# A change to a kernel

A Trainium2 kernel in Tile for eight cores. Each change is traced through the code before it is run; then its result is given, and at the end why.

## The inputs

From the reference program:

~~~python
kernel_name = 'mk_adaln_d1_jaxref_r4_48d38d'
~~~

The reference program's inputs, by name, type and shape, before any split over the cores:

~~~text
L0_attn_x: bfloat16 [4, 1024, 256]
L0_attn_w_qkv: bfloat16 [768, 256]
L0_attn_b_qkv: bfloat16 [768]
L0_attn_w_o: bfloat16 [256, 256]
L0_attn_b_o: bfloat16 [256]
L0_ffn_gate_weight: bfloat16 [32, 256]
L0_ffn_e_score_correction_bias: bfloat16 [32]
L0_ffn_experts_gate_up: bfloat16 [32, 256, 256]
L0_ffn_experts_down: bfloat16 [32, 256, 128]
L0_ffn_shared_gate_w: bfloat16 [256, 256]
L0_ffn_shared_up_w: bfloat16 [256, 256]
L0_ffn_shared_down_w: bfloat16 [256, 256]
L0_c: bfloat16 [4, 256]
L0_wmod: bfloat16 [256, 1536]
~~~

## The kernel

This version passes the check below.

~~~python
import concourse.tile as tile
from concourse import mybir, bass
AF = mybir.ActivationFunctionType
ALU = mybir.AluOpType
AX = mybir.AxisListType
BF = mybir.dt.bfloat16
F16 = mybir.dt.float16
F32 = mybir.dt.float32
F32R = mybir.dt.float32r
B8 = ("core_a", "core_b", "hbm")
def input_shard_spec():
    return {
        "L0_attn_x": (("core_a", "core_b"), None, None),
        "L0_attn_w_qkv": ("hbm", None),
        "L0_attn_b_qkv": ("hbm",),
        "L0_c": (("core_a", "core_b"), None),
    }
def kernel(tc, ins, outs):
    nc = tc.nc
    x_d = ins["L0_attn_x"]
    with (
        tc.sbuf_pool(name="cst", bufs=1) as cst,
        tc.sbuf_pool(name="wrk", bufs=2) as wrk,
        tc.psum_pool(name="psS", bufs=2) as psS,
        tc.psum_pool(name="psG", bufs=3) as psG,
        tc.psum_pool(name="psO", bufs=1) as psO,
        tc.tile_pool(name="drm", bufs=2, space=bass.MemoryType.DRAM) as drm,
    ):
        x_sb = wrk.tile([128, 8, 256], BF, name="x_sb", tag="xs", bufs=1)
        xv = x_d[0].rearrange("(t p) d -> p t d", p=128)
        nc.scalar.dma_start(out=x_sb[:, 0:4, :], in_=xv[:, 0:4, :])
        nc.sync.dma_start(out=x_sb[:, 4:8, :], in_=xv[:, 4:8, :])
        c_col = cst.tile([128, 2], BF, name="c_col")
        nc.scalar.dma_start(out=c_col[:], in_=ins["L0_c"][0].rearrange("(k p) -> p k", p=128))
        wmod = cst.tile([128, 2, 1536], BF, name="wmod")
        wmv = ins["L0_wmod"][:].rearrange("(k p) n -> p k n", p=128)
        nc.sync.dma_start(out=wmod[:, :, 0:512], in_=wmv[:, :, 0:512])
        wqT = cst.tile([128, 2, 384], BF, name="wqT")
        nc.sync.dma_start_transpose(wqT[:], ins["L0_attn_w_qkv"][:])
        b_all = cst.tile([128, 384], BF, name="b_all")
        nc.gpsimd.dma_start(out=b_all[:], in_=ins["L0_attn_b_qkv"][:].rearrange("(o n) -> o n", o=1).broadcast_to([128, 384]))
        nc.sync.dma_start(out=wmod[:, :, 512:1536], in_=wmv[:, :, 512:1536])
        bo_b = cst.tile([128, 256], BF, name="bo_b")
        nc.gpsimd.dma_start(out=bo_b[:], in_=ins["L0_attn_b_o"][:].rearrange("(o n) -> o n", o=1).broadcast_to([128, 256]))
        eb_b = cst.tile([128, 32], BF, name="eb_b")
        nc.gpsimd.dma_start(out=eb_b[:], in_=ins["L0_ffn_e_score_correction_bias"][:].rearrange("(o n) -> o n", o=1).broadcast_to([128, 32]))
        xo = cst.tile([128, 4, 256], BF, name="xo")
        pid = nc.gpsimd.partition_id()
        nc.gpsimd.dma_start(out=xo[:], in_=x_d[0, bass.ds((pid % 2) * 512, 512), :].rearrange("(k p) d -> p k d", p=128))
        woT = cst.tile([128, 2, 256], BF, name="woT")
        nc.sync.dma_start_transpose(woT[:], ins["L0_attn_w_o"][:])
        gtT = cst.tile([128, 2, 32], BF, name="gtT")
        nc.sync.dma_start_transpose(gtT[:], ins["L0_ffn_gate_weight"][:])
        guT = cst.tile([128, 2, 34 * 256], BF, name="guT")
        dnT = cst.tile([128, 34 * 256], BF, name="dnT")
        guf = ins["L0_ffn_experts_gate_up"][:].rearrange("e i h -> (e i) h")
        dnf = ins["L0_ffn_experts_down"][:].rearrange("e o i -> (e o) i")
        for e in range(2):
            nc.sync.dma_start_transpose(guT[:, :, (32 + e) * 256:(32 + e) * 256 + 128], ins["L0_ffn_shared_gate_w"][e * 128:(e + 1) * 128, :])
            nc.sync.dma_start_transpose(guT[:, :, (32 + e) * 256 + 128:(33 + e) * 256], ins["L0_ffn_shared_up_w"][e * 128:(e + 1) * 128, :])
        nc.sync.dma_start_transpose(dnT[:, 32 * 256:34 * 256].rearrange("p (a f) -> p a f", a=2), ins["L0_ffn_shared_down_w"][:])
        for q in range(4):
            nc.sync.dma_start_transpose(guT[:, :, q * 2048:(q + 1) * 2048], guf[q * 2048:(q + 1) * 2048, :])
            nc.sync.dma_start_transpose(dnT[:, q * 2048:(q + 1) * 2048].rearrange("p (a f) -> p a f", a=1), dnf[q * 2048:(q + 1) * 2048, :])
        ones = cst.tile([128, 512], BF, name="ones")
        idf = cst.tile([128, 128], F32, name="idf")
        wq = cst.tile([128, 2, 8, 32], F32R, name="wq")
        wk = cst.tile([128, 2, 8, 32], F32R, name="wk")
        wv = cst.tile([128, 2, 8, 16], BF, name="wv")
        E = cst.tile([128, 128], BF, name="E")
        onesf = cst.tile([128, 1], F32, name="onesf")
        eps = cst.tile([128, 1], F32, name="eps")
        tiny = cst.tile([128, 1], F32, name="tiny")
        mhalf = cst.tile([128, 1], F32, name="mhalf")
        OY = psO.tile([128, 512], F32, name="OY")
        Ov = OY[:, 0:136].rearrange("p (h r d) -> p h r d", h=2, r=4)
        Yv = OY[:, 256:512]
        br2 = cst.tile([1, 2, 8, 32], BF, name="br2")
        V = cst.tile([128, 8, 8, 17], F16, name="V")
        idb = cst.tile([128, 128], BF, name="idb")
        nidx = cst.tile([128, 32], F32, name="nidx")
        ec = cst.tile([128, 2], F32, name="ec")
        sc2 = cst.tile([128, 2, 2], BF, name="sc2")
        mcol = cst.tile([128, 8], F32, name="mcol")
        bcol = cst.tile([128, 5], F32, name="bcol")
        rmask = cst.tile([128, 1], F32, name="rmask")
        st = cst.tile([128, 8, 6], F32, name="st")
        mv = cst.tile([128, 8, 2], F32, name="mv")
        rstd = cst.tile([128, 8], F32, name="rstd")
        nmr = cst.tile([128, 8], F32, name="nmr")
        z = wrk.tile([128, 8, 256], F32, name="z", tag="big")
        E0 = wrk.tile([128, 4096], F32R, name="E0", tag="ev", bufs=1)
        hT = E0[:, 0:2048].rearrange("p (k n) -> p k n", k=2)
        early = [E0[:, 2048 + 512 * i:2560 + 512 * i].bitcast(F32) for i in range(4)]
        KT = cst.tile([128, 2, 1024], F32R, name="KT")
        QT = cst.tile([128, 2, 1024], F32R, name="QT")
        hq = hT.rearrange("p k (s b a) -> p k a b s", b=2, a=8)
        kmh0 = cst.tile([128, 2, 2], F32, name="kmh0")
        kmh1 = cst.tile([128, 2, 2], F32, name="kmh1")
        hT16 = wrk.tile([128, 2, 1024], F16, name="hT16", tag="big")
        def warm(n):
            wm = psG.tile([128, 512], F32, name="wm", tag="gu")
            for _ in range(n):
                nc.tensor.matmul(wm[:], lhsT=ones[:, 0:128], rhs=ones[:], start=True, stop=True)
        def mod_cols(g):
            pm = psG.tile([128, 512], F32, name="pm", tag="gu")
            for n in range(4):
                blk = 6 * g + n
                for k in range(2):
                    nc.tensor.matmul(pm[:, 2 * n:2 * n + 2], lhsT=wmod[:, k, blk * 128:(blk + 1) * 128], rhs=sc2[:, k, :], start=(k == 0), stop=(k == 1))
            yield
            mtmp = wrk.tile([128, 8], F32, name="mtmp")
            nc.vector.tensor_copy(mtmp[:], pm[:, :8])
            mt = mtmp[:].rearrange("p (n t) -> p n t", t=2)
            nc.vector.tensor_tensor(mcol[:, 4 * g:4 * g + 4], mt[:, :, 0], mt[:, :, 1], op=ALU.add)
            nc.vector.tensor_scalar(mcol[:, 4 * g + 2:4 * g + 4], mcol[:, 4 * g + 2:4 * g + 4], 1.0, None, op0=ALU.add)
        def bn(t):
            nc.vector.bn_stats(st[:, t, :], x_sb[:, t, :])
        def aggr(hf):
            for t in range(4 * hf, 4 * hf + 4):
                nc.vector.bn_aggr(mv[:, t, :], st[:, t, :])
            h4 = slice(4 * hf, 4 * hf + 4)
            nc.scalar.activation(rstd[:, h4], mv[:, h4, 1], AF.Ln, bias=eps[:])
            nc.scalar.activation(rstd[:, h4], rstd[:, h4], AF.Exp, scale=-0.5)
        def set_nmr(hf):
            h4 = slice(4 * hf, 4 * hf + 4)
            nc.vector.scalar_tensor_tensor(nmr[:, h4], in0=mv[:, h4, 0], scalar=-1.0, in1=rstd[:, h4], op0=ALU.mult, op1=ALU.mult)
        def set_z(t, eng):
            if eng == "a":
                nc.scalar.activation(z[:, t, :], x_sb[:, t, :], AF.Identity, scale=rstd[:, t:t + 1], bias=nmr[:, t:t + 1])
            else:
                nc.vector.tensor_scalar(z[:, t, :], x_sb[:, t, :], rstd[:, t:t + 1], nmr[:, t:t + 1], op0=ALU.mult, op1=ALU.add)
        def tr_z(hf):
            pz = psS.tile([128, 2, 512], F32, name="pz", tag="S")
            for i in range(4):
                for k in range(2):
                    nc.tensor.transpose(pz[:, k, i * 128:(i + 1) * 128], z[:, 4 * hf + i, k * 128:(k + 1) * 128], idf[:])
            return pz
        def set_hT(hf, pz):
            sl = slice(hf * 512, hf * 512 + 512)
            nc.scalar.activation(hT[:, 0, sl], pz[:, 0, :], AF.Identity, scale=mcol[:, 2:3], bias=mcol[:, 0:1])
            nc.vector.tensor_scalar(hT[:, 1, sl], pz[:, 1, :], mcol[:, 3:4], mcol[:, 1:2], op0=ALU.mult, op1=ALU.add)
            nc.gpsimd.tensor_copy(hT16[:, :, sl], hT[:, :, sl])
        def key_range(kmh):
            km = wrk.tile([128, 2], F32, name="km")
            nc.vector.tensor_tensor(km[:, 0:1], kmh[:, 0, 0:1], kmh[:, 0, 1:2], op=ALU.max)
            nc.vector.tensor_tensor(km[:, 1:2], kmh[:, 1, 0:1], kmh[:, 1, 1:2], op=ALU.min)
            nc.vector.tensor_tensor(km[:], km[:], km[:], op=ALU.mult)
            Ek = wrk.tile([128, 2, 128], BF, name="Ek")
            for i in range(2):
                nc.vector.tensor_scalar(Ek[:, i, :], E[:], km[:, i:i + 1], km[:, i:i + 1], op0=ALU.mult, op1=ALU.mult)
            return Ek
        def mm_k(qd, hf):
            pk = psG.tile([128, 512], F32, name="pk", tag="gu")
            for k in range(2):
                nc.tensor.matmul(pk[:], lhsT=wk[:, k, qd * 4:qd * 4 + 4, :], rhs=hT[:, k, hf * 512:hf * 512 + 512], start=(k == 0), stop=(k == 1))
            return pk
        def mm_q(qd, hf):
            pq = psG.tile([128, 512], F32, name="pq", tag="gu")
            for r2 in range(2):
                o = pq[:].rearrange("p (a b s) -> p a b s", a=4, b=2)[:, :, r2, :]
                for k in range(2):
                    nc.tensor.matmul(o, lhsT=wq[:, k, qd * 4:qd * 4 + 4, :], rhs=hq[:, k, hf * 4:hf * 4 + 4, r2, :], start=(k == 0), stop=(k == 1))
            return pq
        def q_act(hf, pq):
            q_sb, q2 = early[hf], early[2 + hf]
            nc.scalar.activation(q_sb, pq[:], AF.Identity, bias=bcol[:, 0:1])
            nc.scalar.activation(q2, q_sb, AF.Square)
            q4 = wrk.tile([128, 3, 512], BF, name="q4")
            nc.scalar.activation(q4[:, 2, :], q2, AF.Square)
            return q_sb, q4
        def q_split(q_sb, q4):
            nc.vector.scalar_tensor_tensor(q4[:, 0, :], in0=q_sb, scalar=0.0, in1=q4[:, 2, :], op0=ALU.is_gt, op1=ALU.mult)
            nc.gpsimd.tensor_tensor(q4[:, 1, :], q4[:, 2, :], q4[:, 0, :], op=ALU.subtract)
        def calc_c(hf, q4, Ek):
            pc = psG.tile([128, 512], F32, name="pc", tag="gu")
            for i in range(2):
                nc.tensor.matmul(pc[:], lhsT=Ek[:, i, :], rhs=q4[:, i, :], start=(i == 0), stop=(i == 1))
            c1 = early[2 + hf]
            nc.scalar.activation(c1, pc[:], AF.Ln, bias=tiny[:])
            nc.scalar.activation(c1, c1, AF.Exp, scale=0.25)
            return c1
        def set_QT(qd, hf, c1, q_sb):
            nc.vector.scalar_tensor_tensor(QT[:, qd, hf * 512:hf * 512 + 512], in0=c1, scalar=rmask[:], in1=q_sb, op0=ALU.mult, op1=ALU.add)
        def mm_v(g):
            pv = psG.tile([128, 4, 8, 16], F32, name="pv", tag="gu")
            for i in range(4):
                t = 4 * g + i
                for k in range(2):
                    nc.tensor.matmul(pv[:, i], lhsT=hT16[:, k, t * 128:(t + 1) * 128], rhs=wv[:, k, :, :], start=(k == 0), stop=(k == 1))
            return pv
        bva = b_all[:].rearrange("p (h c) -> p h c", c=48)
        bv4 = bva[:, :, 32:48].rearrange("p (o h) c -> p o h c", o=1).broadcast_to([128, 4, 8, 16])
        def set_V(g, pv):
            nc.vector.tensor_tensor(V[:, 4 * g:4 * g + 4, :, 0:16], pv[:], bv4, op=ALU.add)
        wqv = wqT[:].rearrange("p k (h c) -> p k h c", c=48)
        brv = b_all[0:1].rearrange("o (h c) -> o h c", c=48)
        with tc.manual_schedule(engines={mybir.EngineType.PE, mybir.EngineType.Activation, mybir.EngineType.DVE}):
            nc.vector.memset(ones[:], 1.0)
            warm(22)
            nc.vector.memset(idf[:], 0.0)
            nc.gpsimd.affine_select(out=idf[:], in_=idf[:], pattern=[[-1, 128]], compare_op=ALU.not_equal, fill=1.0, base=0, channel_multiplier=1)
            nc.vector.memset(E[:], 0.0)
            nc.gpsimd.memset(wk[:].bitcast(F32), 0.0)
            nc.gpsimd.memset(wq[:].bitcast(F32), 0.0)
            nc.gpsimd.memset(br2[:], 0.0)
            nc.gpsimd.memset(br2[:, 1, :, 16:17], -1.0)
            for t_, v_ in ((onesf, 1.0), (eps, 1e-5), (tiny, 1e-19), (mhalf, -0.5)):
                nc.vector.memset(t_[:], v_)
            for i in range(4):
                nc.vector.memset(E[32 * i:32 * i + 16, 32 * i + 16:32 * i + 17], 1.0)
            nc.vector.memset(OY[:], 0.0)
            nc.scalar.preload_act_table_set("natural_log_exp_and_others")
            for k in range(2):
                nc.gpsimd.tensor_copy(wk[:, k, :, 0:16], wqv[:, k, :, 16:32])
            for k in range(2):
                nc.gpsimd.tensor_scalar(wq[:, k, :, 0:16], wqv[:, k, :, 0:16], 0.25, 0.0, op0=ALU.mult, op1=ALU.add)
            nc.gpsimd.tensor_scalar(br2[:, 0, :, 0:16], brv[:, :, 0:16], 0.25, 0.0, op0=ALU.mult, op1=ALU.add)
            nc.gpsimd.tensor_copy(br2[:, 1, :, 0:16], brv[:, :, 16:32])
            for k in range(2):
                nc.gpsimd.tensor_copy(wv[:, k, :, :], wqv[:, k, :, 32:48])
            nc.scalar.activation(ec[:], c_col[:], AF.Exp, scale=-1.0)
            bn(0)
            bn(1)
            nc.vector.tensor_scalar(ec[:], ec[:], 1.0, None, op0=ALU.add)
            bn(2)
            nc.vector.reciprocal(ec[:], ec[:])
            bn(3)
            aggr(0)
            nc.vector.tensor_tensor(ec[:], ec[:], c_col[:], op=ALU.mult)
            bn(4)
            nc.vector.tensor_copy(sc2[:, :, 0], ec[:])
            set_nmr(0)
            nc.vector.tensor_tensor(sc2[:, :, 1], ec[:], sc2[:, :, 0], op=ALU.subtract)
            mc = mod_cols(0)
            next(mc)
            set_z(0, "a")
            set_z(1, "v")
            bn(5)
            set_z(2, "a")
            set_z(3, "v")
            pz0 = tr_z(0)
            bn(6)
            bn(7)
            aggr(1)
            for _ in mc:
                pass
            set_nmr(1)
            pb = psG.tile([128, 512], F32, name="pb", tag="gu")
            for n in range(4):
                qk, qd = n // 2, n % 2
                nc.tensor.matmul(pb[:, n:n + 1], lhsT=br2[:, qk, qd * 4:qd * 4 + 4, :], rhs=ones[0:1, 0:1], start=True, stop=True)
            nc.tensor.matmul(pb[:, 4:5], lhsT=E[:], rhs=ones[:, 0:1], start=True, stop=True)
            set_z(4, "a")
            set_z(5, "v")
            set_z(6, "a")
            set_z(7, "v")
            set_hT(0, pz0)
            pz1 = tr_z(1)
            nc.vector.tensor_copy(bcol[:], pb[:, :5])
            nc.vector.tensor_scalar(rmask[:], bcol[:, 4:5], 1.0 / 16, None, op0=ALU.mult)
            set_hT(1, pz1)
            pks = [mm_k(0, 0)]
            nc.scalar.activation(KT[:, 0, 0:512], pks[0][:], AF.Identity, bias=bcol[:, 2:3])
            pks.append(mm_k(0, 1))
            nc.scalar.activation(KT[:, 0, 512:1024], pks[1][:], AF.Identity, bias=bcol[:, 2:3])
            pq0 = mm_q(0, 0)
            q0 = q_act(0, pq0)
            for hf in range(2):
                sl = slice(hf * 512, hf * 512 + 512)
                nc.vector.tensor_reduce(kmh0[:, 0, hf:hf + 1], KT[:, 0, sl], axis=AX.X, op=ALU.max)
                nc.vector.tensor_reduce(kmh0[:, 1, hf:hf + 1], KT[:, 0, sl], axis=AX.X, op=ALU.min)
                if hf == 0:
                    pq1 = mm_q(0, 1)
            warm(2)
            q_split(*q0)
            Ek0 = key_range(kmh0)
            c1 = calc_c(0, q0[1], Ek0)
            set_QT(0, 0, c1, q0[0])
            pv0 = mm_v(0)
            q1 = q_act(1, pq1)
            set_V(0, pv0)
            nc.gpsimd.memset(V[:, :, :, 16:17], 1.0)
            pv1 = mm_v(1)
            set_V(1, pv1)
            q_split(*q1)
            c1 = calc_c(1, q1[1], Ek0)
            set_QT(0, 1, c1, q1[0])
        nc.gpsimd.tensor_copy(idb[:], idf[:])
        nc.gpsimd.iota(nidx[:], pattern=[[-1, 32]], base=0, channel_multiplier=0, allow_small_or_imprecise_dtypes=True)
        nc.gpsimd.tensor_scalar(nidx[:], nidx[:], 1e-30, 0.0, op0=ALU.mult, op1=ALU.add)
        KTs = cst.tile([128, 2, 1024], F32R, name="KTs")
        QTs = cst.tile([128, 2, 1024], F32R, name="QTs")
        def prep():
            mc = mod_cols(1)
            next(mc)
            yield
            for _ in mc:
                pass
            gtr = cst.tile([128, 2, 32], F32R, name="gtr")
            nc.gpsimd.tensor_copy(gtr[:], gtT[:])
            scb = wrk.tile([128, 2, 2, 128], BF, name="scb", bufs=1)
            for k in range(2):
                for j in range(2):
                    nc.gpsimd.tensor_scalar(scb[:, k, j, :], ones[:, 0:128], sc2[:, k, j:j + 1], 0.0, op0=ALU.mult, op1=ALU.add)
            yield
            gab = []
            for n, off in ((0, 512), (1, 1280)):
                pg = psG.tile([128, 512], F32, name="pg", tag="gu")
                for k in range(2):
                    for j in range(2):
                        nc.tensor.matmul(pg[:, :256], lhsT=scb[:, k, j, :], rhs=wmod[:, k, off:off + 256], start=(k + j == 0), stop=(k + j == 2))
                yield
                gr = wrk.tile([128, 256], F32, name="gr", bufs=1)
                nc.vector.tensor_copy(gr[:], pg[:, :256])
                sg = wrk.tile([128, 256], F32, name="sg", bufs=1)
                nc.vector.tensor_scalar(sg[:], gr[:], 0.0, 2.0, op0=ALU.is_ge, op1=ALU.mult)
                ab = wrk.tile([128, 256], F32, name="ab", bufs=1)
                nc.vector.tensor_scalar(ab[:], gr[:], -1.0, 0.25, op0=ALU.mult, op1=ALU.max)
                yield
                nc.vector.tensor_tensor(ab[:], ab[:], gr[:], op=ALU.max)
                gt = cst.tile([128, 256], F32, name=f"g{n}")
                nc.vector.scalar_tensor_tensor(gt[:], in0=sg[:], scalar=-1.0, in1=ab[:], op0=ALU.add, op1=ALU.mult)
                gab.append(gt)
                yield
            wo2 = cst.tile([128, 2, 256], F32R, name="wo2")
            for k in range(2):
                nc.gpsimd.tensor_tensor(wo2[:, k, :], woT[:, k, :], gab[0][:], op=ALU.mult)
            gabo = wrk.tile([128, 256], F32, name="gabo", bufs=1)
            nc.gpsimd.tensor_tensor(gabo[:], gab[0][:], bo_b[:], op=ALU.mult)
            for k in range(4):
                nc.gpsimd.tensor_tensor(xb[:, k, :], xo[:, k, :], gabo[:], op=ALU.add)
            sml.update(gtr=gtr, gb=gab[1], wo2=wo2)
        def prep_q1():
            for hf in range(2):
                sl = slice(hf * 512, hf * 512 + 512)
                pk = mm_k(1, hf)
                yield
                nc.vector.tensor_scalar(KT[:, 1, sl], pk[:], bcol[:, 3:4], None, op0=ALU.add)
                yield
                nc.vector.tensor_reduce(kmh1[:, 0, hf:hf + 1], KT[:, 1, sl], axis=AX.X, op=ALU.max)
                yield
                nc.vector.tensor_reduce(kmh1[:, 1, hf:hf + 1], KT[:, 1, sl], axis=AX.X, op=ALU.min)
            qs = []
            for hf in range(2):
                pq = mm_q(1, hf)
                yield
                q_sb, q2 = early[hf], early[2 + hf]
                nc.vector.tensor_scalar(q_sb, pq[:], bcol[:, 1:2], None, op0=ALU.add)
                yield
                nc.gpsimd.tensor_tensor(q2, q_sb, q_sb, op=ALU.mult)
                q4 = wrk.tile([128, 3, 512], BF, name="q4")
                nc.gpsimd.tensor_tensor(q4[:, 2, :], q2, q2, op=ALU.mult)
                qs.append((q_sb, q4))
            yield
            Ek1 = key_range(kmh1)
            yield
            yield
            for q in qs:
                q_split(*q)
                yield
            yield
            for hf, (q_sb, q4) in enumerate(qs):
                c1 = calc_c(hf, q4, Ek1)
                yield
                set_QT(1, hf, c1, q_sb)
            swap(1)
        def swap(qd):
            for T, Ts in ((KT, KTs), (QT, QTs)):
                for g in range(2):
                    nc.sync.dma_start(out=Ts[64 * g:64 * g + 64, qd, :].bitcast(F32), in_=T[64 - 64 * g:128 - 64 * g, qd, :].bitcast(F32))
        sml = {}
        xb = cst.tile([128, 4, 256], F32, name="xb")
        mine = cst.tile([128, 4, 256], BF, name="mine")
        den = cst.tile([128, 4, 2, 8], F32, name="den")
        x1s = cst.tile([128, 4, 256], F32, name="x1s")
        def out_proj(p, a):
            pa = psG.tile([128, 512], F32, name="pa", tag="gu")
            for h in range(2):
                nc.tensor.transpose(pa[:, h * 128:(h + 1) * 128], a[:, h].rearrange("p r d -> p (r d)"), idf[:])
            aT = wrk.tile([128, 2, 2, 64], F32R, name="aT")
            nc.vector.tensor_copy(aT[:].rearrange("p b h s -> p h b s"), pa[:, :256].rearrange("p (h b s) -> p h b s", h=2, b=2))
            po = psG.tile([128, 512], F32, name="po", tag="gu")
            for r2 in range(2):
                nc.tensor.matmul(po[:, :256], lhsT=aT[:, r2].rearrange("p h s -> p (h s)"), rhs=sml["wo2"][:, r2, :], start=(r2 == 0), stop=(r2 == 1))
            nc.vector.tensor_tensor(x1s[:, p, :], po[:, :256], xb[:, p, :], op=ALU.add)
        def S_emit(u):
            p, hf = u // 8, u // 4 % 2
            qd = p // 2
            S = [psS.tile([128, 1024], F32, name="S", tag="S") for _ in range(2)]
            Ps = []
            sl = slice(hf * 512, hf * 512 + 512)
            for g in range(2):
                t = 2 * (u % 4) + g
                for h in range(2):
                    if p == 0 or g == 0:
                        b, K, Q = 64 * (p % 2) + 32 * h, KT, QT
                    else:
                        b, K, Q = 64 * (1 - p % 2) + 32 * h, KTs, QTs
                    nc.tensor.matmul(S[g][:, h * 512:h * 512 + 512], lhsT=K[b:b + 32, qd, t * 128:(t + 1) * 128], rhs=Q[b:b + 32, qd, sl], start=True, stop=True)
            for g in range(2):
                P = wrk.tile([128, 2, 512], BF, name="P", bufs=4)
                nc.scalar.activation(P[:].rearrange("p a b -> p (a b)"), S[g][:], AF.Exp)
                Ps.append(P)
            return Ps
        def AV_emit(u, Ps):
            p = u // 8
            for g in range(2):
                t = 2 * (u % 4) + g
                for h in range(2):
                    for r in range(4):
                        nc.tensor.matmul(Ov[:, h, r, :], lhsT=Ps[g][:, h, r * 128:(r + 1) * 128], rhs=V[:, t, 2 * p + h, :],
                                         start=False, stop=(t == 7), skip_group_check=True)
        avals = {}
        def half_end(p, hf):
            if hf == 0:
                avals[p] = wrk.tile([128, 2, 8, 16], F32, name="a")
            a = avals[p]
            oc = wrk.tile([128, 2, 4, 17], F32, name="oc")
            nc.vector.tensor_copy(oc[:], Ov)
            nc.vector.memset(OY[:, 0:136], 0.0)
            nc.gpsimd.tensor_copy(den[:, p, hf, :].rearrange("p (h r) -> p h r", h=2), oc[:, :, :, 16])
            rec = wrk.tile([128, 2, 4], F32, name="rec")
            nc.vector.reciprocal(rec[:], oc[:, :, :, 16])
            for h in range(2):
                nc.vector.tensor_tensor(a[:, h, 4 * hf:4 * hf + 4, :], oc[:, h, :, 0:16],
                                        rec[:, h].rearrange("p (r o) -> p r o", o=1).broadcast_to([128, 4, 16]), op=ALU.mult)
        chunk = {}
        def chain(p):
            a = avals[p]
            yield "S"
            pa = psG.tile([128, 512], F32, name="pa", tag="gu")
            for h in range(2):
                nc.tensor.transpose(pa[:, h * 128:(h + 1) * 128], a[:, h].rearrange("p r d -> p (r d)"), idf[:])
            yield "W"
            aT = wrk.tile([128, 2, 2, 64], F32R, name="aT")
            nc.vector.tensor_copy(aT[:].rearrange("p b h s -> p h b s"), pa[:, :256].rearrange("p (h b s) -> p h b s", h=2, b=2))
            yield "S"
            x1 = x1s[:, p, :]
            po = psG.tile([128, 512], F32, name="po", tag="gu")
            for r2 in range(2):
                nc.tensor.matmul(po[:, :256], lhsT=aT[:, r2].rearrange("p h s -> p (h s)"), rhs=sml["wo2"][:, r2, :], start=(r2 == 0), stop=(r2 == 1))
            yield "W"
            nc.vector.tensor_tensor(x1, po[:, :256], xb[:, p, :], op=ALU.add)
            yield
            s6 = wrk.tile([128, 6], F32, name="s6")
            nc.vector.bn_stats(s6[:], x1)
            yield
            m2 = wrk.tile([128, 2], F32, name="m2")
            nc.vector.bn_aggr(m2[:], s6[:])
            yield
            ve = wrk.tile([128, 1], F32, name="ve")
            nc.vector.tensor_scalar(ve[:], m2[:, 1:2], 1e-5, None, op0=ALU.add)
            rs = wrk.tile([128, 1], F32, name="rs")
            nc.gpsimd.tensor_tensor(rs[:], ve[:], mhalf[:], op=ALU.pow)
            yield "W"
            z2 = wrk.tile([128, 256], F32, name="z2")
            nc.vector.tensor_scalar(z2[:], x1, m2[:, 0:1], rs[:], op0=ALU.subtract, op1=ALU.mult)
            yield "S"
            pz2 = psG.tile([128, 512], F32, name="pz2", tag="gu")
            h2r = wrk.tile([128, 2, 128], F32R, name="h2r")
            h2 = wrk.tile([128, 2, 128], BF, name="h2")
            for k in range(2):
                nc.tensor.transpose(pz2[:, k * 128:(k + 1) * 128], z2[:, k * 128:(k + 1) * 128], idf[:])
            yield "W"
            for k in range(2):
                nc.vector.tensor_scalar(h2r[:, k, :], pz2[:, k * 128:(k + 1) * 128], mcol[:, 6 + k:7 + k], mcol[:, 4 + k:5 + k], op0=ALU.mult, op1=ALU.add)
            nc.gpsimd.tensor_copy(h2[:], h2r[:])
            chunk[p] = dict(h2=h2)
            yield "S"
            pr = psG.tile([128, 512], F32, name="pr", tag="gu")
            for k in range(2):
                nc.tensor.matmul(pr[:, :32], lhsT=h2r[:, k, :], rhs=sml["gtr"][:, k, :], start=(k == 0), stop=(k == 1))
            sc = wrk.tile([128, 32], F32, name="sc")
            nc.scalar.activation(sc[:], pr[:, :32], AF.Exp, scale=-1.0)
            queue.extend((p, n) for n in range(17))
            yield "S"
            nc.vector.tensor_scalar(sc[:], sc[:], 1.0, None, op0=ALU.add)
            yield
            nc.vector.reciprocal(sc[:], sc[:])
            yield
            sf = wrk.tile([128, 32], F32, name="sf")
            nc.vector.tensor_tensor(sf[:], sc[:], eb_b[:], op=ALU.add)
            yield
            gs = wrk.tile([128, 8], F32, name="gs")
            nc.vector.tensor_reduce(gs[:], sf[:].rearrange("p (g e) -> p g e", e=4), axis=AX.X, op=ALU.max)
            yield
            m8 = wrk.tile([128, 8], F32, name="m8")
            nc.vector.max(m8[:], gs[:])
            yield
            gm = wrk.tile([128, 8], F32, name="gm")
            nc.vector.tensor_scalar(gm[:], gs[:], m8[:, 3:4], None, op0=ALU.is_ge)
            yield
            nc.vector.tensor_tensor(sf[:].rearrange("p (g e) -> p g e", e=4), sf[:].rearrange("p (g e) -> p g e", e=4),
                                    gm[:].rearrange("p (g o) -> p g o", o=1).broadcast_to([128, 8, 4]), op=ALU.mult)
            yield
            nc.vector.tensor_tensor(sf[:], sf[:], nidx[:], op=ALU.add)
            yield
            m8b = wrk.tile([128, 8], F32, name="m8b")
            nc.vector.max(m8b[:], sf[:])
            yield
            wsum = wrk.tile([128, 1], F32, name="wsum")
            w = wrk.tile([128, 32], F32, name="w")
            nc.vector.scalar_tensor_tensor(w[:], in0=sf[:], scalar=m8b[:, 5:6], in1=sc[:], op0=ALU.is_ge, op1=ALU.mult, accum_out=wsum[:])
            yield
            nc.vector.tensor_scalar(wsum[:], wsum[:], 1e-20, None, op0=ALU.add)
            yield
            nc.vector.reciprocal(wsum[:], wsum[:])
            yield
            cmb = wrk.tile([128, 32], BF, name="cmb")
            nc.vector.tensor_scalar(cmb[:], w[:], wsum[:], 1.25, op0=ALU.mult, op1=ALU.mult)
            yield "S"
            pt = psG.tile([128, 1024], BF, name="pt", tag="gu")
            nc.tensor.transpose(pt[:32, :128], cmb[:], idb[:])
            yield "W"
            cT = wrk.tile([32, 128], BF, name="cT")
            nc.vector.tensor_copy(cT[:], pt[:32, :128])
            cb = cbs[p % 2]
            if p < 3:
                cd = drm.tile([32, 128], BF, name="cd")
                nc.sync.dma_start(out=cd[:], in_=cT[:])
                for g in range(2):
                    nc.sync.dma_start(out=cb[:, 16 * g:16 * g + 16, :], in_=cd[16 * g:16 * g + 16, :].rearrange("(o e) t -> o e t", o=1).broadcast_to([128, 16, 128]))
                timers.append([p, 6.5])
            else:
                yield "S"
                for g in range(8):
                    pcb = psG.tile([128, 4, 128], F32, name="pcb", tag="gu")
                    for e in range(4):
                        nc.tensor.matmul(pcb[:, e, :], lhsT=idb[0:32, 4 * g + e:4 * g + e + 1].broadcast_to([32, 128]), rhs=cT[:], start=True, stop=True)
                    nc.scalar.activation(cb[:, 4 * g:4 * g + 4, :], pcb[:], AF.Identity)
                    if g == 3:
                        yield "S"
            if p == 3:
                chunk[p]["cb"] = cb
        cbs = [wrk.tile([128, 32, 128], BF, name=f"cb{i}", tag="big") for i in range(2)]
        queue = []
        half = []
        pend = []
        chains = []
        stuck = [None]
        timers = []
        def drip(n=1):
            for _ in range(n):
                if not chains or stuck[0] == "S":
                    return
                stuck[0] = next(chains[0], "E")
                if stuck[0] == "E":
                    chains.pop(0)
                    stuck[0] = None
        def hop():
            if stuck[0] == "S":
                stuck[0] = None
                drip()
        def pair(p, n):
            j = ([16] + list(range(16)))[n]
            h2 = chunk[p]["h2"]
            G = psG.tile([128, 2, 2, 128], F32, name="G", tag="gu")
            for gu in range(2):
                for e in range(2):
                    for k in range(2):
                        o = (2 * j + e) * 256 + gu * 128
                        nc.tensor.matmul(G[:, gu, e, :], lhsT=guT[:, k, o:o + 128], rhs=h2[:, k, :], start=(k == 0), stop=(k == 1))
            th = wrk.tile([128, 256], BF, name="th", bufs=3)
            g2 = G[:, 0].rearrange("p e t -> p (e t)")
            nc.scalar.activation(th[:], g2, AF.Tanh, scale=0.5)
            w1 = wrk.tile([128, 256], BF, name="w1", bufs=3)
            nc.vector.scalar_tensor_tensor(w1[:], in0=th[:], scalar=1.0, in1=g2, op0=ALU.add, op1=ALU.mult)
            half.append((p, n, j, G, w1))
        def second():
            p, n, j, G, w1 = half.pop(0)
            u2 = G[:, 1].rearrange("p e t -> p (e t)")
            w2 = wrk.tile([128, 256], BF, name="w2", bufs=12)
            nc.vector.tensor_tensor(w2[:], w1[:], u2, op=ALU.mult)
            hand(p, n, j, w2[:])
        def hand(p, n, j, w2):
            hc = wrk.tile([128, 256], BF, name="hc", bufs=6)
            if j < 16:
                cb = cbs[p % 2]
                weigh.append(lambda: nc.gpsimd.tensor_tensor(hc[:], w2, cb[:, 2 * j:2 * j + 2, :].rearrange("p e t -> p (e t)"), op=ALU.mult))
            else:
                weigh.append(lambda: nc.gpsimd.tensor_scalar(hc[:], w2, 0.5, 0.0, op0=ALU.mult, op1=ALU.add))
            pend.append([p, n, j, hc, 0])
        weigh = []
        def weights(most=2):
            k = 0
            for q in pend:
                if q[4] == 0 and weigh and (q[1] == 0 or "cb" in chunk[q[0]]) and k < most:
                    weigh.pop(0)()
                    q[4] = 1
                    k += 1
                elif q[4] == 0:
                    break
                else:
                    q[4] += 1
        def down():
            p, n, j, hc, _ = pend.pop(0)
            for e in range(2):
                nc.tensor.matmul(Yv, lhsT=hc[:, e * 128:(e + 1) * 128], rhs=dnT[:, (2 * j + e) * 256:(2 * j + e + 1) * 256], start=False, stop=(n == 16 and e == 1), skip_group_check=True)
            if n == 16:
                yg = wrk.tile([128, 256], F32, name="yg")
                nc.vector.tensor_tensor(yg[:], Yv, sml["gb"][:], op=ALU.mult)
                if p < 3:
                    nc.vector.memset(Yv, 0.0)
                nc.gpsimd.tensor_tensor(mine[:, p, :], yg[:], x1s[:, p, :], op=ALU.add)
        def downs(most, age=4):
            for _ in range(most):
                if pend and pend[0][4] >= age and pend[0][1] < 16:
                    down()
        def last_down():
            if pend and pend[0][4] >= 3 and pend[0][1] == 16:
                down()
                return True
        def moe_step(dt):
            for t in timers:
                t[1] -= dt
            while timers and timers[0][1] <= 0:
                p, _ = timers.pop(0)
                chunk[p]["cb"] = True
            if queue and len(pend) + len(half) < 12 and all("cb" in chunk[q] for q in {v[0] for v in pend + half} - {queue[0][0]}):
                pair(*queue.pop(0))
            if len(half) > 1 or (half and not queue):
                second()
            weights()
        def quad_step():
            for t in timers:
                t[1] -= 1.6
            while timers and timers[0][1] <= 0:
                p, _ = timers.pop(0)
                chunk[p]["cb"] = True
            if queue and len(weigh) < 6 and len(pend) < 11 and all("cb" in chunk[q] for q in {v[0] for v in pend} - {queue[0][0]}):
                take = [queue.pop(0)]
                if take[0][1] > 0 and queue and queue[0][0] == take[0][0]:
                    take.append(queue.pop(0))
                p = take[0][0]
                h2 = chunk[p]["h2"]
                js = [([16] + list(range(16)))[n] for _, n in take]
                ex = [2 * j + e for j in js for e in range(2)]
                w = 128 * len(ex)
                G = psS.tile([128, 2, 512], F32, name="G4", tag="S")
                for gu in range(2):
                    for i, e in enumerate(ex):
                        for k in range(2):
                            o = e * 256 + gu * 128
                            nc.tensor.matmul(G[:, gu, i * 128:(i + 1) * 128], lhsT=guT[:, k, o:o + 128], rhs=h2[:, k, :], start=(k == 0), stop=(k == 1))
                tw = wrk.tile([128, 2, 512], BF, name="tw", tag="P", bufs=4)
                th, w1 = tw[:, 0], tw[:, 1]
                nc.scalar.activation(th[:, :w], G[:, 0, :w], AF.Tanh, scale=0.5)
                nc.vector.scalar_tensor_tensor(w1[:, :w], in0=th[:, :w], scalar=1.0, in1=G[:, 0, :w], op0=ALU.add, op1=ALU.mult)
                drip(1)
                w2 = wide[len(wide_used) % 4]
                wide_used.append(0)
                nc.vector.tensor_tensor(w2[:, :w], w1[:, :w], G[:, 1, :w], op=ALU.mult)
                for (_, n), j in zip(take, js):
                    i = 256 * take.index((p, n))
                    hand(p, n, j, w2[:, i:i + 256])
            weights(4)
        pr0 = prep()
        pr1 = prep_q1()
        swap(0)
        with tc.manual_schedule(engines={mybir.EngineType.PE, mybir.EngineType.Activation, mybir.EngineType.DVE}):
            Ps = {0: S_emit(0)}
            for u in range(32):
                if u + 1 < 32:
                    Ps[u + 1] = S_emit(u + 1)
                end = last_down()
                if end:
                    moe_step(1.3)
                    moe_step(1.3)
                drip(2)
                AV_emit(u, Ps.pop(u))
                if u < 15:
                    for _ in range(2):
                        next(pr1, None)
                if u % 4 == 3:
                    half_end(u // 8, u // 4 % 2)
                hop()
                drip(5)
                if not end:
                    moe_step(1.3)
                    moe_step(1.3)
                downs(3)
                if u < 7:
                    next(pr0, None)
                    next(pr0, None)
                if u % 8 == 7:
                    chains.append(chain(u // 8))
                hop()
            while half:
                second()
            wt = wrk.tile([128, 4, 512], BF, name="wt", tag="xs", bufs=1)
            wide = [wt[:, i] for i in range(4)]
            wide_used = []
            while chains or queue or pend:
                last_down()
                drip(6)
                quad_step()
                downs(4, 3)
                hop()
        every = wrk.tile([128, 4, 8, 256], BF, name="every", tag="ev", bufs=1)
        ov = outs[0][:].rearrange("b s d -> (b s) d").rearrange("(r k p) f -> p k r f", r=8, k=4)
        with tc.collective(replica_groups=[list(range(8))], shared_outs=[every[:]], sems=4) as cc:
            for k in range(4):
                cc.remote_dma_broadcast_einops(every[:, k], mine[:, k], remote_sem=cc.sems[k], repeat="R p f -> S p R f")
            for k in range(4):
                cc.wait_inc(cc.sems[k], 16, acquire=[every[:, k]])
        for k in range(4):
            nc.sync.dma_start(out=ov[:, k], in_=every[:, k])
~~~

## The check

Each version is built for the chip and then run in the instruction-level simulator with its race detector on. The run must end, and the outputs must be finite and agree with the reference within bounds. A version can fail by a data race, a semaphore race, a deadlock, NaN or inf, wrong values, a read of memory that it has not written, or a refusal by the build. The simulator fills memory that was never written with NaN and refuses most reads of bytes that still belong to an earlier tile. Tile gives a tile its slot at its first write; tiles of one tag take their slots in the order in which the code first writes them, while other ready work may be reordered; a deadlock over slots is found when the kernel is built. The race detector takes semaphore waits and drains, with what follows from them, as order. Queue order serves between TensorE's matmuls and transposes, except in the row-tile case below; on another engine it does not order a compute instruction's write after an earlier compute instruction's read, whatever the distance. It also counts as data races, when nothing orders them, two engines on one PSUM bank and 32-partition quadrant, reads included; two matmuls from different row tiles of one tiling mode into one bank and quadrant; and two Pool instructions in which different Q7 cores both read or both write the same 16 partitions, the cores being counted from each operand's start partition. A wait on an engine's compute instruction covers its earlier compute instructions. Most reads of SBUF or PSUM bytes last written under another tensor's name are refused, padding included.

## Change 1, to the kernel above

~~~diff
--- before.py
+++ after.py
@@ -7,6 +7,8 @@
 F16 = mybir.dt.float16
 F32 = mybir.dt.float32
 F32R = mybir.dt.float32r
+DEN_LO = 8.7e-27
+DEN_HI = 2.5e30
 B8 = ("core_a", "core_b", "hbm")
 def input_shard_spec():
     return {
@@ -426,7 +428,7 @@
                 nc.vector.tensor_tensor(a[:, h, 4 * hf:4 * hf + 4, :], oc[:, h, :, 0:16],
                                         rec[:, h].rearrange("p (r o) -> p r o", o=1).broadcast_to([128, 4, 16]), op=ALU.mult)
         chunk = {}
-        def chain(p):
+        def chain(p, redo=False):
             a = avals[p]
             yield "S"
             pa = psG.tile([128, 512], F32, name="pa", tag="gu")
@@ -459,21 +461,23 @@
             yield "S"
             pz2 = psG.tile([128, 512], F32, name="pz2", tag="gu")
             h2r = wrk.tile([128, 2, 128], F32R, name="h2r")
-            h2 = wrk.tile([128, 2, 128], BF, name="h2")
+            h2 = chunk[p]["h2"] if redo else wrk.tile([128, 2, 128], BF, name="h2")
             for k in range(2):
                 nc.tensor.transpose(pz2[:, k * 128:(k + 1) * 128], z2[:, k * 128:(k + 1) * 128], idf[:])
             yield "W"
             for k in range(2):
                 nc.vector.tensor_scalar(h2r[:, k, :], pz2[:, k * 128:(k + 1) * 128], mcol[:, 6 + k:7 + k], mcol[:, 4 + k:5 + k], op0=ALU.mult, op1=ALU.add)
             nc.gpsimd.tensor_copy(h2[:], h2r[:])
-            chunk[p] = dict(h2=h2)
+            if not redo:
+                chunk[p] = dict(h2=h2)
             yield "S"
             pr = psG.tile([128, 512], F32, name="pr", tag="gu")
             for k in range(2):
                 nc.tensor.matmul(pr[:, :32], lhsT=h2r[:, k, :], rhs=sml["gtr"][:, k, :], start=(k == 0), stop=(k == 1))
             sc = wrk.tile([128, 32], F32, name="sc")
             nc.scalar.activation(sc[:], pr[:, :32], AF.Exp, scale=-1.0)
-            queue.extend((p, n) for n in range(17))
+            if not redo:
+                queue.extend((p, n) for n in range(17))
             yield "S"
             nc.vector.tensor_scalar(sc[:], sc[:], 1.0, None, op0=ALU.add)
             yield
@@ -516,7 +520,7 @@
             cT = wrk.tile([32, 128], BF, name="cT")
             nc.vector.tensor_copy(cT[:], pt[:32, :128])
             cb = cbs[p % 2]
-            if p < 3:
+            if p < 3 and not redo:
                 cd = drm.tile([32, 128], BF, name="cd")
                 nc.sync.dma_start(out=cd[:], in_=cT[:])
                 for g in range(2):
@@ -531,7 +535,7 @@
                     nc.scalar.activation(cb[:, 4 * g:4 * g + 4, :], pcb[:], AF.Identity)
                     if g == 3:
                         yield "S"
-            if p == 3:
+            if p == 3 and not redo:
                 chunk[p]["cb"] = cb
         cbs = [wrk.tile([128, 32, 128], BF, name=f"cb{i}", tag="big") for i in range(2)]
         queue = []
@@ -580,7 +584,7 @@
                 weigh.append(lambda: nc.gpsimd.tensor_tensor(hc[:], w2, cb[:, 2 * j:2 * j + 2, :].rearrange("p e t -> p (e t)"), op=ALU.mult))
             else:
                 weigh.append(lambda: nc.gpsimd.tensor_scalar(hc[:], w2, 0.5, 0.0, op0=ALU.mult, op1=ALU.add))
-            pend.append([p, n, j, hc, 0])
+            pend.append([p, n, j, hc, 0, w2])
         weigh = []
         def weights(most=2):
             k = 0
@@ -594,15 +598,105 @@
                 else:
                     q[4] += 1
         def down():
-            p, n, j, hc, _ = pend.pop(0)
+            p, n, j, hc, _, _ = pend.pop(0)
             for e in range(2):
                 nc.tensor.matmul(Yv, lhsT=hc[:, e * 128:(e + 1) * 128], rhs=dnT[:, (2 * j + e) * 256:(2 * j + e + 1) * 256], start=False, stop=(n == 16 and e == 1), skip_group_check=True)
             if n == 16:
-                yg = wrk.tile([128, 256], F32, name="yg")
-                nc.vector.tensor_tensor(yg[:], Yv, sml["gb"][:], op=ALU.mult)
-                if p < 3:
-                    nc.vector.memset(Yv, 0.0)
-                nc.gpsimd.tensor_tensor(mine[:, p, :], yg[:], x1s[:, p, :], op=ALU.add)
+                finish(p)
+        def finish(p):
+            yg = wrk.tile([128, 256], F32, name="yg")
+            nc.vector.tensor_tensor(yg[:], Yv, sml["gb"][:], op=ALU.mult)
+            if p < 3:
+                nc.vector.memset(Yv, 0.0)
+            nc.gpsimd.tensor_tensor(mine[:, p, :], yg[:], x1s[:, p, :], op=ALU.add)
+            done.add(p)
+        done = set()
+        def check_den():
+            ok = wrk.tile([128, 64], F32, name="ok", bufs=1)
+            dv = den[:].rearrange("p a b c -> p (a b c)")
+            nc.vector.tensor_scalar(ok[:], dv, DEN_LO, None, op0=ALU.is_ge)
+            cnt = wrk.tile([128, 1], F32, name="cnt", bufs=1)
+            nc.vector.scalar_tensor_tensor(ok[:], in0=dv, scalar=DEN_HI, in1=ok[:], op0=ALU.is_le, op1=ALU.mult, accum_out=cnt[:])
+            yield
+            pn = psG.tile([128, 512], F32, name="pn", tag="gu")
+            nc.tensor.matmul(pn[0:1, 0:1], lhsT=cnt[:], rhs=onesf[:], start=True, stop=True)
+            yield
+            nc.vector.tensor_scalar(bad[:], pn[0:1, 0:1], -1.0, 8192.0, op0=ALU.mult, op1=ALU.add)
+        bad = cst.tile([1, 1], mybir.dt.int32, name="bad")
+        def exact_attention(p):
+            qd = p // 2
+            a = wrk.tile([128, 2, 8, 16], F32, name="a")
+            avals[p] = a
+            for h in range(2):
+                b = 64 * (p % 2) + 32 * h
+                for r in range(8):
+                    S = psS.tile([128, 1024], F32, name="Sx", tag="S")
+                    for n in range(2):
+                        nc.tensor.matmul(S[:, n * 512:n * 512 + 512], lhsT=QT[b:b + 16, qd, r * 128:(r + 1) * 128],
+                                         rhs=KT[b:b + 16, qd, n * 512:n * 512 + 512], start=True, stop=True)
+                    mx = wrk.tile([128, 1], F32, name="mx")
+                    nc.vector.tensor_reduce(mx[:], S[:], axis=AX.X, op=ALU.max)
+                    nc.vector.tensor_scalar(mx[:], mx[:], -1.0, None, op0=ALU.mult)
+                    P = wrk.tile([128, 1024], BF, name="Px", tag="P", bufs=4)
+                    nc.scalar.activation(P[:], S[:], AF.Exp, bias=mx[:])
+                    pT = psG.tile([128, 1024], BF, name="pT", tag="gu")
+                    for t in range(8):
+                        nc.tensor.transpose(pT[:, t * 128:(t + 1) * 128], P[:, t * 128:(t + 1) * 128], idb[:])
+                    PT = wrk.tile([128, 1024], BF, name="PTx", tag="P", bufs=4)
+                    nc.vector.tensor_copy(PT[:], pT[:])
+                    po = psG.tile([128, 512], F32, name="pox", tag="gu")
+                    for t in range(8):
+                        nc.tensor.matmul(po[:, 0:17], lhsT=PT[:, t * 128:(t + 1) * 128], rhs=V[:, t, 2 * p + h, :], start=(t == 0), stop=(t == 7))
+                    rx = wrk.tile([128, 1], F32, name="rx")
+                    nc.vector.reciprocal(rx[:], po[:, 16:17])
+                    nc.vector.tensor_scalar(a[:, h, r, :], po[:, 0:16], rx[:], None, op0=ALU.mult)
+        def redo_pair(p, n, w2, hc):
+            j = ([16] + list(range(16)))[n]
+            h2 = chunk[p]["h2"]
+            G = psG.tile([128, 2, 2, 128], F32, name="G", tag="gu")
+            for gu in range(2):
+                for e in range(2):
+                    for k in range(2):
+                        o = (2 * j + e) * 256 + gu * 128
+                        nc.tensor.matmul(G[:, gu, e, :], lhsT=guT[:, k, o:o + 128], rhs=h2[:, k, :], start=(k == 0), stop=(k == 1))
+            tw = wrk.tile([128, 2, 512], BF, name="tw", tag="P", bufs=4)
+            th, w1 = tw[:, 0, 0:256], tw[:, 1, 0:256]
+            g2, u2 = (G[:, i].rearrange("p e t -> p (e t)") for i in range(2))
+            nc.scalar.activation(th, g2, AF.Tanh, scale=0.5)
+            nc.vector.scalar_tensor_tensor(w1, in0=th, scalar=1.0, in1=g2, op0=ALU.add, op1=ALU.mult)
+            if w2 is None:
+                w2 = tw[:, 0, 256:512]
+            nc.vector.tensor_tensor(w2, w1, u2, op=ALU.mult)
+            if hc is None:
+                hc = tw[:, 1, 256:512]
+            elif hc is False:
+                return
+            if j < 16:
+                nc.gpsimd.tensor_tensor(hc, w2, cbs[p % 2][:, 2 * j:2 * j + 2, :].rearrange("p e t -> p (e t)"), op=ALU.mult)
+            else:
+                nc.gpsimd.tensor_scalar(hc, w2, 0.5, 0.0, op0=ALU.mult, op1=ALU.add)
+            return hc
+        def redo():
+            assert not half and not chains
+            nc.vector.memset(Yv, 0.0)
+            current = min(set(range(4)) - done)
+            for p in range(4):
+                exact_attention(p)
+                for _ in chain(p, True):
+                    pass
+                flying = {v[1]: v for v in pend if v[0] == p}
+                for n in range(17):
+                    if n in flying:
+                        v = flying[n]
+                        redo_pair(p, n, v[5], v[3][:] if v[4] else False)
+                    elif (p, n) not in queue:
+                        assert p <= current
+                        j = ([16] + list(range(16)))[n]
+                        hc = redo_pair(p, n, None, None)
+                        for e in range(2):
+                            nc.tensor.matmul(Yv, lhsT=hc[:, e * 128:(e + 1) * 128], rhs=dnT[:, (2 * j + e) * 256:(2 * j + e + 1) * 256], start=False, stop=(n == 16 and e == 1), skip_group_check=True)
+                if p in done:
+                    finish(p)
         def downs(most, age=4):
             for _ in range(most):
                 if pend and pend[0][4] >= age and pend[0][1] < 16:
@@ -691,12 +785,24 @@
             wt = wrk.tile([128, 4, 512], BF, name="wt", tag="xs", bufs=1)
             wide = [wt[:, i] for i in range(4)]
             wide_used = []
-            while chains or queue or pend:
+            test = check_den()
+            def tail():
                 last_down()
                 drip(6)
                 quad_step()
                 downs(4, 3)
                 hop()
+            while chains:
+                tail()
+                next(test, None)
+            for _ in test:
+                pass
+        flag = nc.values_load(bad[0:1, 0:1], min_val=0, max_val=8192)
+        with tc.If(flag > 0):
+            redo()
+        with tc.manual_schedule(engines={mybir.EngineType.PE, mybir.EngineType.Activation, mybir.EngineType.DVE}):
+            while queue or pend:
+                tail()
         every = wrk.tile([128, 4, 8, 256], BF, name="every", tag="ev", bufs=1)
         ov = outs[0][:].rearrange("b s d -> (b s) d").rearrange("(r k p) f -> p k r f", r=8, k=4)
         with tc.collective(replica_groups=[list(range(8))], shared_outs=[every[:]], sems=4) as cc:
~~~

### Trace

1. The hunks, in order.
 - Two constants, DEN_LO and DEN_HI.
 - `chain(p, redo=False)`. With redo, `h2` is `chunk[p]["h2"]` (tag h2 in `wrk`), the `chunk` and `queue` updates are skipped, and the `cb` broadcast always takes the matmul branch (tag gu).
 - `pend` entries gain a sixth field, `w2`.
 - `down` has its tail split into `finish`, which records `done`.
 - New functions: `check_den` (ok, cnt, `pn` in gu, `bad` int32 in `cst`), `exact_attention` (tags a, S, P, gu, mx, rx), `redo_pair` (gu, P) and `redo` (Yv, all four p).
 - The last loop is split at `values_load(bad)` and `tc.If(flag > 0)`, with the rest of the queue in a second manual schedule.

2. `check_den`: who writes `den`? `half_end` writes `den[:, p, hf, :]` for p 0..3 and hf 0..1, so 8 slices of 8 columns make all 64. The generator is created after the u loop, so all are written. `cnt` is an fp32 sum of 64 flags per partition, and `lhsT=cnt[:]` [128,1] with `onesf` gives one number, 128*64 = 8192 when all are good. `bad` is then 0, written on partition 0 by VectorE from one PSUM input, which the Trainium skill's PSUM page allows. The bank of `pn` is its own gu tile. Nothing is wrong here.

3. `pend` has six fields. `weights` uses q[0], q[1] and q[4]; `downs` and `last_down` use [4] and [1]; `down` unpacks six. The comprehensions use v[0]. All agree.

4. State at the branch. `while half: second()` has emptied `half`, and `quad_step` never fills it. `while chains` ends when chain 3 is popped. Items of p = 3 with n > 0 are weighed only once `"cb" in chunk[3]`, set in the last lines of chain 3. Could p = 3 then be done? n = 16 needs all earlier items taken down with ages of 3 and up, and after the pop only one trip's remainder runs, so 3 is not in `done`, and `min(set(range(4)) - done)` has a member. The asserts hold.

5. `wide` reuse: the slot of an entry already weighed may belong to a later entry too. `redo` walks n upward, so the later entry rewrites its w2 after the earlier one has used it, and a weighed entry carries its own hc. This order is right.

6. `exact_attention`: does it touch bad partitions? b is 0, 32, 64 or 96, with 16 rows from each of QT and KT, both fully written before. The score tile is [128,1024] fp32 in tag S, two banks, each matmul one bank. `Px` and `PTx` are 2 KiB, as tag P's tiles are. The new `a` tiles replace `avals[p]`, so the old ones are not read again. Tag a: two slots, and `a` of p = 0 is last read by its own redo chain, so slots rotate in order.

7. `cbs` in the redo: p = 0 writes cbs[0], p = 1 cbs[1], p = 2 cbs[0], p = 3 cbs[1]. The final content fits p = 2 and 3, the only ones that can still be pending. `cbs` are two tiles in tag big with 2 slots; their life simply stretches. No new first write on that tag follows them, so nothing waits.

8. `h2`: how many tiles, how many slots? `wrk` is opened with `bufs=2`, and `wrk.tile([128, 2, 128], BF, name="h2")` gives no bufs and no tag of its own, so the tag h2 has 2 slots. Chains 0, 1, 2 and 3 each create one in their first pass: tiles h2_0, h2_1, h2_2, h2_3. In the passing kernel h2_0 is last read by the `pair` matmuls of p = 0, and then h2_2 takes its slot.

9. After the change, who touches h2_0 last? In `redo`, p = 0: `h2 = chunk[p]["h2"] if redo else ...` picks h2_0 again, `nc.gpsimd.tensor_copy(h2[:], h2r[:])` writes it, and `redo_pair(0, n, ...)` reads `chunk[p]["h2"]` for 17 values of n (p = 0 is in `done`, so none are flying or queued). The same happens to h2_1 for p = 1. Python traces `redo()` whatever the flag's value, since `tc.If` only makes the block conditional at run time. These accesses are therefore part of the program.

10. Is a slot free for h2_2? A tile is released after all of its accessors. h2_0 and h2_1 have accessors inside the If, so both slots stay held until that block has been scheduled. h2_2 gets its slot at its first write, the `tensor_copy` of chain 2, at u around 24 to 31. That write must wait for a release of h2_0 or h2_1.

11. Can the If go before chain 2's write? The If follows `values_load(bad)`. `bad` depends on `den` of p = 3, written in `half_end(3, 1)` at u = 31, and the If block itself reads and writes things chain 2 and 3 produce: `Yv`, `x1s[:, 2]`, `cbs`, and h2_2 and h2_3 in its own p = 2 and 3 passes. The manual schedule also fixes PE, Activation and DVE order, with `pair(2, ...)` matmuls reading h2_2 ahead of the later work. So h2_2 waits for the redo and the redo waits for h2_2. Does anything break the circle, such as another bufs value for h2, or a `cst` home? The diff's `h2` line keeps the same call, and no copy of h2 is made. The circle stands.

12. Other tiles kept over the passes: `x1s`, `xb`, `mine`, `V`, `KT` and `QT` are single `cst` tiles. `hc` in `pend` is reached only for flying entries, still live anyway. `sml` holds `cst` tiles and `gb` one of them. No second circle is seen.

13. Weighing: the count, the bookkeeping and the numerics of the redo hold on paper. The fault is in tag h2, four tiles over two slots with the first two needed again inside the If. It does not depend on schedule or data, and it is met while the slots are assigned, before any run. The forecast is a deadlock over slots found by the build.

Verdict before the run: it deadlocks (chance of passing: 4 in 100).

### Result

The version deadlocked.

~~~text
concourse.bass_interp.DeadlockException: Deadlock detected!
Tile h2_1940 (needed by I-1955, InstTensorCopy from kernel.py::470) is waiting for a slot of tag 'h2' (without tag= or offset=, a tile's tag is its name) of pool 'wrk' (bufs=2); all of that tag's slots are held by h2_1343, h2_833.
If the tiles on a line above must be live at the same time, raise bufs= for their tag or give some of them another tag.
Core 0, ins I-2157, InstMatmult from kernel.py::567 deadlocked waiting for instruction I-1955, InstTensorCopy from kernel.py::470 to complete in instruction I-2157
Core 0, ins I-2158, InstMatmult from kernel.py::567 deadlocked waiting for instruction I-1955, InstTensorCopy from kernel.py::470 to complete in instruction I-2158
Core 0, ins I-2158, InstMatmult from kernel.py::567 deadlocked waiting for instruction I-2157, InstMatmult from kernel.py::567 to start in instruction I-2158
Core 0, ins I-2159, InstMatmult from kernel.py::567 deadlocked waiting for instruction I-2158, InstMatmult from kernel.py::567 to start in instruction I-2159
Core 0, ins I-2161, InstMatmult from kernel.py::567 deadlocked waiting for instruction I-2158, Ins
~~~

## Trying a fix

Steps 8 to 11 found it: I-1955 is the tensor_copy that first writes h2_1940, and h2_833 and h2_1343 hold both slots for redo. Four chunk tiles stay live together, so tag h2 needs four slots; redo needs no other change.

~~~diff
--- before.py
+++ after.py
@@ -462,5 +462,5 @@
             pz2 = psG.tile([128, 512], F32, name="pz2", tag="gu")
             h2r = wrk.tile([128, 2, 128], F32R, name="h2r")
-            h2 = chunk[p]["h2"] if redo else wrk.tile([128, 2, 128], BF, name="h2")
+            h2 = chunk[p]["h2"] if redo else wrk.tile([128, 2, 128], BF, name="h2", bufs=4)
             for k in range(2):
                 nc.tensor.transpose(pz2[:, k * 128:(k + 1) * 128], z2[:, k * 128:(k + 1) * 128], idf[:])
~~~

Only the four first-pass chains create h2 tiles, so with four slots none waits for redo. The cost is two more tiles of 512 bytes, 1 KiB per partition; a count of the pools gives about 204 KiB of the roughly 208 KiB usable. No other tag shows early tiles needed again in redo with later ones still to be placed. The remaining risk is a fault in the branch or the split queue that the deadlock hid. Chance of passing: 80 in 100.

The patched version was refused by the build.

~~~text
[INTERNAL_ERROR] [NCC_INLA001] Unhandled exception with message: === BIR verification failed ===
Reason: Instruction output is consumed by FP32r matmult I-316 but is not rounded to FP32r
Instruction: I-328
Opcode: Activation
Instruction Source: (Activation: I-328)Source Kernel "test_kernel:timed_kernel"File "kernel.py",line 169
~~~

### A second try, on top of the first

The slot deadlock is gone; a second fault that it hid now shows. By a count of lines, kernel.py 169 is the Identity activation of q_act. Its output q_sb is early[hf], a slice of E0 viewed as F32. Counting back from I-328, I-316 is likely the first matmul of mm_k(0, 0), which reads hT, other columns of the same F32R tile E0. The kernel without tc.If passed with this mixture, so likely the branch leaves the verifier judging writers of a tensor without regard to order and columns. Every compute write into E0 must then be rounded. Six write early as F32: two each in q_act, calc_c and prep_q1. A tile of its own would cost 8 KiB, since every keeps tag ev at 16 KiB; by the earlier count under 5 KiB remain.

~~~diff
--- before.py
+++ after.py
@@ -167,6 +167,6 @@
         def q_act(hf, pq):
             q_sb, q2 = early[hf], early[2 + hf]
-            nc.scalar.activation(q_sb, pq[:], AF.Identity, bias=bcol[:, 0:1])
-            nc.scalar.activation(q2, q_sb, AF.Square)
+            nc.scalar.activation(q_sb.bitcast(F32R), pq[:], AF.Identity, bias=bcol[:, 0:1])
+            nc.scalar.activation(q2.bitcast(F32R), q_sb, AF.Square)
             q4 = wrk.tile([128, 3, 512], BF, name="q4")
             nc.scalar.activation(q4[:, 2, :], q2, AF.Square)
@@ -180,6 +180,6 @@
                 nc.tensor.matmul(pc[:], lhsT=Ek[:, i, :], rhs=q4[:, i, :], start=(i == 0), stop=(i == 1))
             c1 = early[2 + hf]
-            nc.scalar.activation(c1, pc[:], AF.Ln, bias=tiny[:])
-            nc.scalar.activation(c1, c1, AF.Exp, scale=0.25)
+            nc.scalar.activation(c1.bitcast(F32R), pc[:], AF.Ln, bias=tiny[:])
+            nc.scalar.activation(c1.bitcast(F32R), c1, AF.Exp, scale=0.25)
             return c1
         def set_QT(qd, hf, c1, q_sb):
@@ -349,7 +349,7 @@
                 yield
                 q_sb, q2 = early[hf], early[2 + hf]
-                nc.vector.tensor_scalar(q_sb, pq[:], bcol[:, 1:2], None, op0=ALU.add)
-                yield
-                nc.gpsimd.tensor_tensor(q2, q_sb, q_sb, op=ALU.mult)
+                nc.vector.tensor_scalar(q_sb.bitcast(F32R), pq[:], bcol[:, 1:2], None, op0=ALU.add)
+                yield
+                nc.gpsimd.tensor_tensor(q2.bitcast(F32R), q_sb, q_sb, op=ALU.mult)
                 q4 = wrk.tile([128, 3, 512], BF, name="q4")
                 nc.gpsimd.tensor_tensor(q4[:, 2, :], q2, q2, op=ALU.mult)
~~~

All compute writes into E0 now have an F32R output, as hT, KT and wo2 already have, and reads keep their F32 view. The rounding of q_sb ends in the F32R tile QT anyway, and c1 is a shift common to all keys, which the softmax divides out. The remaining risks are the F32 memsets of wk and wq and the F32 DMAs into KTs and QTs, though the kernel without the branch passed with those, and a verifier that also looks at other writers. Chance of passing: 73 in 100.

The patched version passed the check.

The run confirms that four slots end the deadlock and that both patches together pass; the patched version was not run on a chip. The first try's patch is a cure: it gives up 1 KiB per partition, and one `cst` tile with a slice per chunk would also serve. The second gives up precision in `q_sb`, `q2` and `c1`. No matmul in the code reads those columns of E0 as `early`, so the six casts only satisfy the verifier and mend no wrong operand. Its reading of I-316, the blame on the branch and the statement that the deadlock hid this refusal are guesses, and no run tested the six casts singly.

## Why change 1 failed

Tag h2 takes `bufs=2` from `wrk`, and a tile gives its slot back only after its last accessor. "The check" states that a slot is taken at the first write, and the message names the two tiles that hold the slots. Before the change no h2 tile was read after the expert matmuls of its own chunk, so two slots served four chunks. The body of `tc.If(flag > 0)` is traced whatever the flag, and its passes for p = 0 and 1 became late accessors of the two oldest tiles. The `DEN_LO` threshold does not touch slots.

The runs showed a second refusal once the slots sufficed. Its rule is in the verifier's message: an instruction output consumed by an FP32r matmul must be rounded to FP32r. The activation named writes `early`, an F32 view of E0, while `hT` takes other columns of the same tile. The code shows no such read of those columns by a matmul, and the kernel before the change mixed the two views and passed. What made the verifier join them is not shown. Writing `early` through `.bitcast(F32R)` meets the rule.

On a chip. The build stops while the instructions are being ordered, so no program exists and nothing reaches a chip.

The trace in hindsight. The forecast was right, and steps 8 to 11 decided it. The trace ended at the deadlock and did not foresee the refusal over FP32r, which was met only after it.

Step 4 holds: the entry n = 16 of p = 3 is taken down only by `last_down`, which opens a trip, and it cannot be weighed before chain 3 sets `cb`. After the trip that pops chain 3, `tail()` has no further call before the If, so 3 is not in `done`.

Step 9's "none are flying or queued" rests on p = 0 being in `done`, which the step did not count out.

Steps 7 and 12 agree with the runs: once tag h2 has four slots, the patched version builds, so neither tag big nor another tag closes a second circle. Nothing printed shows whether the run that passed took the If, so the redo's numerics are not shown to have been tested.

To carry over. When a change lets a later block reuse tiles from earlier passes, count the tiles made under that tag against its bufs and find each tile's new last accessor, including accesses inside a runtime If. A deadlock found while the kernel is built can hide a later refusal, so one cured message does not settle the version.
